# A change to a kernel

A Trainium2 kernel in raw Bass. Each change is traced through the code before it is run; then its result is given, and at the end why.

## The inputs

From the reference program:

~~~python
kernel_name = 'mk_decoder_preln_d1_seqx_r4_0c82c5'
~~~

The reference program's inputs, by name, type and shape:

~~~text
x: float32 [16, 128, 256]
ctx_1024: float32 [16, 128, 256]
mask_1x1xSxS2_bk0: bool [1, 1, 128, 128]
L0_attn_W_Q: float32 [16, 64, 256]
L0_attn_b_Q: float32 [16, 64]
L0_attn_W_K: float32 [16, 64, 256]
L0_attn_b_K: float32 [16, 64]
L0_attn_W_V: float32 [16, 64, 256]
L0_attn_b_V: float32 [16, 64]
L0_attn_W_O: float32 [16, 256, 64]
L0_attn_b_O: float32 [256]
L0_xattn_Wq: float32 [256, 256]
L0_xattn_bq: float32 [256]
L0_xattn_Wk: float32 [256, 256]
L0_xattn_bk: float32 [256]
L0_xattn_Wv: float32 [256, 256]
L0_xattn_bv: float32 [256]
L0_xattn_Wo: float32 [256, 256]
L0_xattn_bo: float32 [256]
L0_ffn_gate_w: float32 [8, 256]
L0_ffn_gate_b: float32 [8]
L0_ffn_rms_w: float32 [8]
L0_ffn_w1: float32 [8, 256, 512]
L0_ffn_b1: float32 [8, 512]
L0_ffn_w2: float32 [8, 512, 256]
L0_ffn_b2: float32 [8, 256]
~~~

## The kernel

This version passes the check below. Parts that the changes do not touch are left out, as marked.

~~~python
from collections import namedtuple
from contextlib import ExitStack
import concourse.bass as bass
# ... lines 4 to 9 stand in the diff
AX = mybir.AxisListType
P = 128
D = 256
KD = D // P
GROUPS = 4
TILES = 4
GT = TILES * P
QUADS = 16
PERIOD = QUADS
# ... lines 19 to 21 left out
EXPERTS, HID = 8, 512
MCH = EXPERTS * HID // P
EARLY = 9
PIECE = 512
# ... lines 26 to 30 left out
BQ2, BV2, B1 = 24, 26, 28
BK2 = B1 + MCH
NBIAS = BK2 + 2
Count = namedtuple("Count", "credit per")
def nth(count, ph, g, i):
    return count.credit + GROUPS * sum(count.per[:ph]) + g * count.per[ph] + i + 1
# ... lines 37 to 39 left out
SPLIT = Count(0, (8, 2, 0))
SPLIT_F2 = Count(2, (8, 2, 0))
# ... lines 42 to 48 left out
OPROJ = Count(2, (8, 2, 0))
# ... lines 50 to 52 left out
MSTEP = Count(0, (0, 0, MCH))
MSTEP_F2 = Count(2, (0, 0, MCH))
MSTEP_F4 = Count(4, (0, 0, MCH))
# ... lines 56 to 68 left out
def ring(ph, g, n):
    return (QUADS * (GROUPS * ph + g) + n) % RING
def build(nc, x, ctxT, mask, pieces, gateT, biases, rows, out):
    with ExitStack() as ctx:
        def sb(name, shape, dt):
            return ctx.enter_context(nc.sbuf_tensor(name, shape, dt))
        def bank(name):
            return ctx.enter_context(nc.psum_tensor(name, [P, 512], F32))
        def sem(name):
            return ctx.enter_context(nc.semaphore(name))
        arena = sb("arena", [P, MCH * 2 * PIECE], F32R)
# ... lines 80 to 94 left out
        AT = region(2048).rearrange("p (r s c) -> p r s c", r=2, s=2)
        assert work == MCH * 2 * PIECE
        KS = arena[0:96, 4096:12288].rearrange("p (r u h t) -> p r u h t", r=2, u=4, h=2)
        QS = arena[0:96, 12288:16384].rearrange("p (r u t) -> p r u t", r=2, u=4)
        PT = sb("PT", [P, 2, 2, 512], F32R)
        XT = sb("XT", [P, 2, KD, GT], F32R)
        qkv = sb("qkv", [P, 4096], F32)
        V = qkv[:, 0:2048].rearrange("p (r t h c) -> p r t h c", r=2, t=TILES, h=4)
        LT = qkv[0:2 * EXPERTS, 0:GT]
        K = qkv[:, 2048:3072].rearrange("p (r c) -> p r c", r=2)
        Q = qkv[:, 3072:4096].rearrange("p (r c) -> p r c", r=2)
        gate = sb("gate", [P, KD, 2, EXPERTS], F32R)
        probs = sb("probs", [P, RING, 512], F32)
        xs = sb("xs", [P, GROUPS * TILES, D], F32)
        xn = sb("xn", [P, TILES, D], F32)
        craw = sb("craw", [P, KD * GT], F32)
        yo = craw[:, :].rearrange("p (t d) -> p t d", t=TILES)
        wst = sb("wst", [P, 4, PIECE], F32)
        V2 = wst[:, :, :].rearrange("p t (u c) -> p t u c", u=8)
        ident = sb("ident", [P, P], F32)
        bias = sb("bias", [P, NBIAS], F32)
        rowc = sb("rowc", [P, 2 * D + 2 * EXPERTS], F32)
# ... lines 117 to 124 stand in the diff
        rinv = sb("rinv", [P, 4, 4], F32)
        st = sb("st", [P, TILES, 6], F32)
        mv = sb("mv", [P, TILES, 2], F32)
        ve = sb("ve", [P, TILES], F32)
        rstd = sb("rstd", [P, TILES], F32)
        shift = sb("shift", [P, TILES], F32)
        lg = sb("lg", [P, 5, TILES * EXPERTS], F32)
        gs = sb("gs", [P, 8, TILES], F32)
        oraw = sb("oraw", [P, 2, 512], F32)
        opart = sb("opart", [P, 512], F32)
        early = (craw[:, 0:PIECE], craw[:, PIECE:2 * PIECE], opart[:, :])
        b2raw = sb("b2raw", [EXPERTS, D], F32)
        b2half = sb("b2half", [EXPERTS, 2, D], F32R)
        ones = sb("ones", [P, P], F32R)
        stage = nc.dram_tensor("stage", (2, 2, P, GT), F32, kind="Internal").ap()
        A0, A1, S0, S1, T, O, Y0, Y1 = (bank(n) for n in ("A0", "A1", "S0", "S1", "T", "O", "Y0", "Y1"))
        S, Y = (S0, S1), (Y0, Y1)
        H = (A0, A1, S0, S1)
# ... lines 143 to 153 left out
        out_dma = sem("out_dma")
        ready = sem("ready")
        ready_v = sem("ready_v")
# ... lines 157 to 173 left out
        o_hi = sem("o_hi")
        o_lo = sem("o_lo")
        v_zero = sem("v_zero")
        oproj = sem("oproj")
# ... lines 178 to 190 left out
        y_read = sem("y_read")
# ... lines 192 to 204 left out
        lt_copy = sem("lt_copy")
        lg_ps = sem("lg_ps")
        lg_v = sem("lg_v")
        lg_a = sem("lg_a")
# ... lines 209 to 215 stand in the diff
        kq_in = [sem("kq_in0"), sem("kq_in1")]
        kq_first = sem("kq_first")
        k_first = [sem("k_first_hi"), sem("k_first_lo")]
        sp_gate = sem("sp_gate")
# ... lines 220 to 236 left out
        XT1 = ((3, 4), (2, 3))
        ALL = tuple(range(TILES))
        STATS1 = ({0: ALL}, {-6: ALL[:2], -5: ALL[2:]})
        STATS_PARTED = {-8: ALL[:2], -7: ALL[2:]}
# ... lines 241 to 247 stand in the diff
        HALF_AT = {0: 0, 4: 1}
        CROSS = ((0, 1), (0, 0), (1, 0), (1, 1))
        def opening(g):
            return isinstance(g, int) and g == 0
# ... lines 252 to 259 left out
        def steps(name, ph, g, v, lag=0):
            v -= lag
            ahead = ph == 2 or ph == 1 and g > 0
            if name == "exp":
# ... lines 264 to 269 left out
                return [(q,)] if 0 <= q < QUADS else []
            if name in ("quad", "cross", "even", "odd"):
# ... lines 272 to 274 left out
                return [(q,)] if wanted and 0 <= q < QUADS else []
            if name in ("qk", "v"):
# ... lines 277 to 283 left out
                if name == "qk" and isinstance(g, int) and g == 1 and v in KEYS_SECOND:
# ... lines 285 to 293 left out
            if name == "proj":
                q = v - SCORES[ph]
                if ph == 0:
                    return [(q // 2, (2 * (q % 2), 2 * (q % 2) + 1))] if 0 <= q < QUADS else []
                late = not (isinstance(g, int) and g == GROUPS - 1)
                return {9: [(0, (0, 1))], 10: [(0, (2, 3))], 16 + late: [(1, (0, 1))],
                        17 + late: [(1, (2, 3))]}.get(q, [])
            if name == "bias":
                at = BIAS_AT[0 if ph == 0 else 1 if g < GROUPS - 1 else 2]
                return [(at.index(v + lag),)] if v + lag in at else []
            if name == "residual":
                at = QUADS - 1 if ph == 0 else RESIDUAL1[g == GROUPS - 1]
# ... lines 306 to 318 left out
                return [] if v not in tiles else [()] if name == "aggr" else [(tiles[v],)]
# ... lines 320 to 324 left out
            if name == "aggr":
                second = ph == 1 and isinstance(g, int) and g == 1
# ... lines 327 to 343 left out
        def run(order, does, ph, g, earlier, slots=PERIOD, later=()):
            skip = SKIP if ph == 1 and opening(g) else 0
            for n in range(skip, slots):
# ... lines 347 to 353 left out
                for name, what, lags in order[kind if kind < len(order) else 0]:
                    for p, gg, v in [(*e, n - skip + (i + 1) * PERIOD) for i, e in reversed([*enumerate(earlier)])] \
                            + [(ph, g, n)] + [(*e, n - PERIOD + (SKIP if e == (1, 0) else 0)) for e in later]:
                        if p < 2 or name in ("stats", "aggr", "norm", "xt0", "xt1"):
# ... lines 358 to 376 left out
        LEAD = len(FIRST_EXPERTS)
        UP_AHEAD = {5: (0,), 8: (1,), 11: (2,), 12: (3,), 14: (4,), 16: (5,)}
        GELU_AHEAD = (0, 1)
        LOW_AHEAD = (0, 1)
        def last_part(ph, g):
# ... lines 382 to 387 stand in the diff
            return V2[:, 2 * job:2 * job + 2, :, :].rearrange(
                "p t u (h c) -> p (t u) h c", h=4)[:, :, 0:4:3, :]
        def bank1(g, i):
            return (A0, A1)[(i + (g == 0)) % 2]
        def v2_raw(g, job):
# ... lines 393 to 416 left out
        def acc_v(g, job):
            if opening(g) and job == 1:
                return O[:, 0:D]
            return A1[:, D:2 * D] if opening(g) and job == 3 else A1[:, 0:D]
# ... lines 421 to 450 left out
        DVE_ORDER = (
            (("inverse", "odd", (0, 0)), ("probs", "odd", (1, 0)), ("xp", "xp_out", (0, 0)),
             ("qk", "q_out", (0, 0)), ("max", "even", (0, 0)), ("out", "odd", (1, 0)),
             ("inverse", "even", (0, 0)), ("out_low", "odd", (1, 0)), ("residual", "residual", (3, 6)),
             ("stats", "stats", (0, 0)), ("aggr", "aggr", (0, 0)), ("norm", "norm", (0, 0))),
            (("probs", "cross", (0, 4)), ("inverse", "cross", (0, 2)), ("out", "cross", (0, 5)),
             ("max", "cross", (0, 0)), ("xt1", "xt1_out", (0, 0)),
             ("qk", "q_out", (0, 0)), ("xt0", "xt0_out", (0, 0)), ("stats", "stats", (0, 0)),
             ("aggr", "aggr", (0, 0)), ("norm", "norm", (0, -1)), ("residual", "residual", (3, 6))),
            (("xt1", "xt1_out", (0, 0)), ("qk", "q_out", (0, 0)),
             ("stats", "stats", (0, 0)), ("aggr", "aggr", (0, 0)), ("norm", "norm", (0, 0)),
             ("xt0", "xt0_out", (0, 0))),
            (("inverse", "cross", (0, 2)), ("out", "cross", (0, 5)), ("probs", "cross", (0, 4)),
             ("max", "cross", (0, 0)), ("qk", "q_out", (0, 0)),
             ("residual", "residual", (3, 6)), ("stats", "stats", (0, 0)), ("aggr", "aggr", (0, 0)),
             ("norm", "norm", (0, -1))),
            (("probs", "odd", (1, 0)), ("out", "odd", (1, 0)), ("out_low", "odd", (1, 0)),
             ("max", "cross", (0, 0)), ("stats", "stats", (0, 0))),
            (("max", "even", (0, 0)), ("qk", "q_out", (0, 0)), ("inverse", "even", (0, 0))),
            (("probs", "odd", (1, 0)), ("max", "even", (0, 0)), ("out", "odd", (1, 0)),
             ("inverse", "even", (0, 0)), ("out_low", "odd", (1, 0)), ("stats", "stats", (0, 0))),
# ... lines 472 to 478 stand in the diff
             ("ctx", "ctx", (0, 0))),
            (("aggr", "aggr", (0, 0)),),
            (("normalise", "quad", (1, 2)), ("out_hi", "cross", (0, 5)), ("out_low", "cross", (0, 6)),
             ("bias", "bias", (3, 6)), ("ctx", "ctx", (0, 0)), ("aggr", "aggr", (0, 0))),
# ... lines 483 to 488 left out
        def _(sp):
            def tokens(g):
                sp.dma_start(xs[:, TILES * g:TILES * (g + 1), :], x[g]).then_inc(x_in, 16)
            def context(g):
                sp.dma_start(craw[:, :].rearrange("p (k t) -> p k t", k=KD),
                             ctxT[g]).then_inc(c_in, 16)
            for t in range(2):
                sp.dma_start(xs[:, t:t + 1, :], x[0][:, t:t + 1, :]).then_inc(x_tile[t], 16)
            for i in range(4):
                sp.dma_start(wst[:, i, :], pieces[w_piece(i)]).then_inc(w_in[i], 16)
            for j in range(4, N1 + N2):
                weight_ready(sp, j - 4)
                sp.dma_start(wst[:, j % 4, :], pieces[w_piece(j)]).then_inc(w_in[j % 4], 16)
                if 6 <= j < 5 + GROUPS:
                    tokens(j - 5)
                if j == 10:
                    context(0)
            def first_experts():
                sp.wait_ge(c_lo, nth(CTX, 1, GROUPS - 1, 0))
                for m in range(3):
                    sp.dma_start(raw_expert(m), pieces[N1 + N2 + m]).then_inc(w_in[m], 16)
            def experts(g):
                for j in range(4):
                    m = 4 * g + j
                    if isinstance(g, int) and m < 3:
                        continue
                    if isinstance(g, int) and m == EARLY:
                        sp.wait_ge(pv_ps, nth(SLOT_F2, 1, GROUPS - 1, QUADS - 1))
                    if not isinstance(g, int) or m >= EARLY:
                        sp.wait_ge(e_split, m - 3)
                    elif m >= 3:
                        sp.wait_ge(e_split, m - 2)
                    sp.dma_start(raw_expert(m) if isinstance(g, int) else wst[:, j, :],
                                 pieces[N1 + N2 + m]).then_inc(w_in[j], 16)
            def stack_free(g, r):
                if opening(g):
                    if r:
                        sp.wait_ge(oproj, nth(OPROJ, 0, GROUPS - 1, CHUNKS1 - 1))
                    else:
                        sp.wait_ge(k_zero, 2)
                        sp.wait_ge(qk_ps, nth(QK, 0, GROUPS - 1, 15))
                else:
                    sp.wait_ge(scores_ps, nth(SLOT, 1, g, 8 * r + 7 - QUADS))
            def stage_keys(g, r):
                sp.wait_ge(qk_lo, nth(QK_F1, 1, g, CROSS.index((r, 1))))
                if g > 0:
                    sp.wait_ge(*((kq_in[1], KQ_IN[1] * g) if r else (kq_first, KQ_FIRST * g)))
                for s in range(2):
                    sp.dma_start(stage[r, s], KP[:, r, s, :].bitcast(F32)).then_inc(k_staged[r], 16)
            def stack_keys(g, r):
                if g == 0 and r == 1:
                    sp.wait_ge(k_zero, 4)
                else:
                    stack_free(g, r)
                sp.wait_ge(k_staged[r], keys_staged(r, g + 1))
                for i, s in enumerate((0, 1, 0)):
                    for h in range(2):
                        sp.dma_start(KS[32 * i + 16 * h:32 * i + 16 * h + 16, r, :, h, :].bitcast(F32),
                                     stage[r, s].rearrange("(u h d) t -> h d u t", h=2, d=DH2)[h]
                                     ).then_inc(kq_in[1] if r else kq_first, 16)
            def queries(g, r, us, i, s):
                sp.wait_ge((qk_hi, qk_lo)[s], nth((QK_HI, QK_F1)[s], 1, g, CROSS.index((r, 0))))
                for u in us:
                    sp.dma_start(QS[32 * i:32 * i + 32, r, u, :].bitcast(F32),
# ... lines 553 to 558 left out
            def first_keys(s):
                sp.wait_ge((qk_hi, qk_lo)[s], nth((QK_HI, QK_F1)[s], 1, 0, 0))
                sp.dma_start(stage[0, s], KP[:, 0, s, :].bitcast(F32)).then_inc(k_first[s], 16)
            def first_stack(i, s):
                sp.wait_ge(k_first[s], 16)
                for h in range(2):
                    sp.dma_start(KS[32 * i + 16 * h:32 * i + 16 * h + 16, 0, :, h, :].bitcast(F32),
                                 stage[0, s].rearrange("(u h d) t -> h d u t", h=2, d=DH2)[h]
                                 ).then_inc(kq_first, 16)
            for g in range(GROUPS):
                if g + 1 < GROUPS:
                    sp.wait_ge(c_lo, nth(CTX, 1, g, 0))
# ... lines 571 to 593 left out
                    stage_keys(g, 1)
                    stack_queries(g, 1, PAIRS, ((2, 1),))
                    stack_keys(g, 1)
            for g in range(4):
                experts(g)
# ... lines 599 to 608 stand in the diff
                for i, (a, b) in enumerate(((0, 0), (0, 1), (1, 0))):
                    mm = pe.matmul(acc, lhs[a], rhs[b], start=first and i == 0,
                                   stop=last and i == 2, skip_group_check=shared)
                return mm
            def tokens_done(ph, g, k):
# ... lines 614 to 617 left out
            def bank_free(g, i):
                if g > 0 and i == 0:
                    pe.wait_ge(v_lo, nth(VJ_F1, 1, g - 1, g == 1))
                elif g == 0 and i == 0:
                    pe.wait_ge(v_lo, nth(VJ_F1, 0, GROUPS - 1, 15))
                    pe.wait_ge(xp_lo, xpe(1, g, 3))
                elif g == 0 and i == 1:
                    pe.wait_ge(qk_lo, nth(QK_F1, 0, GROUPS - 1, 15))
                elif g > 0 and i < 3:
# ... lines 627 to 629 left out
            def project_qk(ph, g, job, halves):
# ... lines 631 to 650 left out
                for k in halves:
                    if ph == 0 and opening(g) and job == 0:
                        tokens_done(ph, g, k)
                    mm = three(bank[:, :], [piece(i, s, k, col, col + P) for s in (0, 1)],
                               [src[:, s, k, :] for s in (0, 1)], k == 0, k == KD - 1)
                if 1 in halves:
                    mm.then_inc(qk_ps, 1)
            def project_v(ph, g, job, halves):
                if ph == 0:
                    if opening(g) and job == 2:
                        pe.wait_ge(v_lo, nth(VJ_F1, ph, g, 0))
                    elif not (opening(g) and job < 4):
# ... lines 663 to 669 left out
                else:
# ... lines 671 to 674 left out
                    tiles = [(2 * job + h, bank1(g, 4 + job)[:, h * D:(h + 1) * D]) for h in halves]
                weight_ready(pe, w_order(i) - 1)
                for t, acc in tiles:
                    for k in range(KD):
                        mm = three(acc,
                                   [src[:, s, k, t * P:(t + 1) * P] for s in (0, 1)],
                                   [piece(i, s, k, 0, D) for s in (0, 1)],
                                   k == 0, k == KD - 1)
                if 1 in halves:
                    mm.then_inc(v_ps, 1)
            def scores(ph, g, n):
# ... lines 686 to 689 left out
                    pe.wait_ge(kq_first, KQ_FIRST * (g + 1))
                elif n in (4, 8):
                    pe.wait_ge(kq_in[n // 8], KQ_IN[n // 8] * (g + 1))
                if n == 0 and opening(g):
# ... lines 694 to 700 stand in the diff
                    b = n % 4
                    acc, at = S[n % 2][:, 256 * j:256 * (j + 1)], slice(b * P, (b + 1) * P)
                    r, u = n // 8, n % 8 // 4 * 2 + j
                    mm = pe.matmul(acc.rearrange("p (h c) -> p h c", h=2), QS[:, r, u, at],
                                   KS[:, r, u, :, at], start=False, stop=True, skip_group_check=True)
                mm.then_inc(scores_ps, 1)
            def chunk_scores(g, c):
                pe.wait_ge(qk_lo, nth(QK_F1, 0, g, 2 * c + 1))
                pe.wait_ge(exped, nth(SLOT_F2, 0, g, 2 * c - 1))
                for b in range(TILES):
                    at = slice(b * P, (b + 1) * P)
                    for h in range(2):
                        rows_ = slice(h * DH1, (h + 1) * DH1)
                        mm = pe.matmul(S[h][:, at], Q[rows_, c % 2, at], K[rows_, c % 2, at],
                                       start=True, stop=True)
                        if b == TILES - 1:
                            mm.then_inc(scores_ps, 1)
            def transpose_probs(ph, g, n):
                pe.wait_ge(normed, nth(SLOT, ph, g, n))
                pe.wait_ge(pt_lo, nth(SLOT_F1, ph, g, n - 1))
                for u in range(4):
                    mm = pe.transpose(T[:, u * P:(u + 1) * P], probs[:, ring(ph, g, n), u * P:(u + 1) * P],
                                      ident[:, :])
                mm.then_inc(pt_ps, 1)
            def probs_v(ph, g, n):
                if n % 2 == 0:
                    return
                pe.wait_ge(pt_lo, nth(SLOT_F1, ph, g, n))
# ... lines 729 to 735 stand in the diff
                if n in (1, 3):
                    pe.wait_ge(v_lo, nth(VJ_F1, ph, g, n // 2))
                for m in (n - 1, n):
                    r, i, b = m // 8, m % 8 // 4, m % 4
                    for u in range(4):
                        mm = pe.matmul(O[32 * u:32 * u + 32, b * P:(b + 1) * P],
# ... lines 742 to 744 left out
                    mm.then_inc(pv_ps, 1)
            def chunk_v(g, c):
                if c % 2 == 0:
                    pe.wait_ge(v_lo, nth(VJ_F1, 0, g, 2 * c + 3))
                pe.wait_ge(o_lo, nth(SPLIT_F2, 0, g, c - 1))
                for b in range(TILES):
                    for h in range(2):
                        mm = pe.matmul(O[h * DH1:(h + 1) * DH1, b * P:(b + 1) * P],
# ... lines 753 to 755 left out
                        if b == TILES - 1:
                            mm.then_inc(pv_ps, 1)
            def project_out(ph, g, c, tiles):
                chunks = CHUNKS1 if ph == 0 else 2
                pe.wait_ge(o_lo, nth(SPLIT_F2, ph, g, c))
                i, k = (4 * (c // 2) + 3, c % 2) if ph == 0 else (N1 + 3, c)
                if c == 0:
                    if ph == 0 and opening(g):
                        pe.wait_ge(b2_sum, 1)
                    pe.wait_ge(y_read, nth(GRP_F1, ph, g, -1))
                weight_ready(pe, w_order(i) - 1)
                for t in tiles:
                    mm = three(Y[t // 2][:, (t % 2) * D:(t % 2 + 1) * D],
                               [AT[:, c % 2, s, t * P:(t + 1) * P] for s in (0, 1)],
                               [piece(i, s, k, 0, D) for s in (0, 1)],
                               c == 0 and t % 2 == 0, c == chunks - 1, True)
                if tiles[-1] == TILES - 1:
                    mm.then_inc(oproj, 1)
            def transpose_tokens(ph, g, banks, free, halves=range(KD)):
# ... lines 775 to 777 left out
                for k in halves:
                    if free[k]:
                        pe.wait_ge(*free[k])
                    for t in range(TILES):
# ... lines 782 to 786 left out
                        mm = pe.transpose(banks[k][:, t * P:(t + 1) * P], xn[:, t, k * P:(k + 1) * P],
                                          ident[:, :])
                    mm.then_inc(xt_ps, 1)
            def transpose_part(ph, g, i):
# ... lines 791 to 793 left out
                for j in range(2):
                    t, k = i // 2 * 2 + j, i % 2
                    mm = pe.transpose(A1[:, D + j * P:D + (j + 1) * P], xn[:, t, k * P:(k + 1) * P],
                                      ident[:, :])
                mm.then_inc(xp_ps, 1)
            def transpose_group(ph, g, k):
                if ph == 0 and opening(g):
                    free = (None, None)
                elif ph == 1 and g > 0:
# ... lines 803 to 810 left out
            def sum_b2(ph, g, n):
                if ph == 0 and opening(g) and n == 8:
                    pe.wait_ge(b2_split, 2)
                    for i in range(2):
                        mm = pe.matmul(Y0[:, 0:D], ones[0:EXPERTS, :], b2half[:, i, :], start=i == 0, stop=i == 1)
                    mm.then_inc(b2_ps, 1)
# ... lines 817 to 819 left out
            def up(g, m):
# ... lines 821 to 824 left out
                for k in range(KD):
                    mm = three(H[m % 4][:, :], [arena[:, m * 2 * PIECE + s * PIECE + k * P:
                                                      m * 2 * PIECE + s * PIECE + (k + 1) * P]
                                                for s in (0, 1)],
                               [XT[:, s, k, :] for s in (0, 1)], k == 0, k == KD - 1)
                mm.then_inc(f1_ps, 1)
            def down(g, m):
# ... lines 832 to 844 stand in the diff
                for i, (k, s) in enumerate(((0, 0), (0, 1), (1, 0), (1, 1))):
                    mm = pe.matmul(T[0:2 * EXPERTS, :], gate[:, k, :, :].rearrange("p s e -> p (s e)"),
                                   XT[:, s, k, :], start=i == 0, stop=i == 3)
                mm.then_inc(lt_ps, 1)
            def logits_back(g):
                pe.wait_ge(lt_copy, g + 1)
                pe.sem_inc(pe_gate, 1)
                for t in range(TILES):
                    mm = pe.transpose(T[:, t * 2 * EXPERTS:(t + 1) * 2 * EXPERTS], LT[:, t * P:(t + 1) * P],
                                      ident[0:2 * EXPERTS, 0:2 * EXPERTS])
                mm.then_inc(lg_ps, 1)
            def between_slots(ph, g, n):
                sum_b2(ph, g, n)
                if ph == 2:
                    if n == 16:
                        pe.wait_ge(pt_lo, nth(SLOT_F1, 1, GROUPS - 1, QUADS - 1))
# ... lines 861 to 863 left out
                    for m in UP_AHEAD.get(n, ()):
                        if m in (2, 3):
                            pe.wait_ge(exped, nth(SLOT_F2, 1, GROUPS - 1, QUADS - 4 + m))
# ... lines 867 to 874 left out
            def experts(g):
                first = isinstance(g, int) and g == 0
                last = isinstance(g, int) and g == GROUPS - 1
                lag = 4 if first else 2
                for m in range(6 if first else 0, MCH + lag):
                    if m == MCH - 1 and not last:
                        transpose_tokens(2, g + 1, (T, O), ((lg_v, g * LGV + 1), None))
                    if m < MCH:
# ... lines 883 to 897 left out
        def _(act):
            for t in range(2, TILES):
                act.dma_start(xs[:, t:t + 1, :], x[0][:, t:t + 1, :]).then_inc(x_tile[t], 16)
            act.dma_start(bias[:, :], biases).then_inc(b_in, 16)
            act.dma_start(rowc[:, :], rows[0:1, 0:2 * D + 2 * EXPERTS].to_broadcast(
                [P, 2 * D + 2 * EXPERTS])).then_inc(b_in, 16)
# ... lines 904 to 912 left out
            def part_hi(ph, g, i):
# ... lines 914 to 919 left out
                act.activation(tokens_t(ph, g)[:, 0, k, cols], A1[:, D:2 * D], ACT.Copy).then_inc(xp_hi, 1)
# ... lines 921 to 926 left out
            def qk_evac(ph, g, job):
                if ph == 0:
# ... lines 929 to 932 left out
                    act.activation(K[:, c % 2, :], bank_qk(ph, g, job)[:, :], ACT.Identity,
                                   bias=bias[:, BK1 + c:BK1 + c + 1]).then_inc(qk_lo, 1)
# ... lines 935 to 948 left out
                act.activation((KP if is_k else QP)[:, c, 0, :], bank[:, :], ACT.Identity,
                               bias=bias[:, col:col + 1]).then_inc(qk_hi, 1)
            def v_evac(ph, g, job):
# ... lines 952 to 958 left out
                else:
                    if g == 0:
                        act.wait_ge(v_zero, 1)
                    else:
                        act.wait_ge(pv_ps, nth(SLOT_F2, ph, g - 1, QUADS - 3 + 2 * job))
# ... lines 964 to 966 left out
            def normalise(ph, g, tiles):
# ... lines 968 to 974 left out
                for t in tiles:
                    last = act.activation(xn[:, t, :], xs[:, g * TILES + t, :], ACT.Identity,
                                          bias=shift[:, t:t + 1], scale=rstd[:, t:t + 1])
                if tiles[-1] == TILES - 1:
                    last.then_inc(ln_x, 1)
            def exp_probs(ph, g, n):
# ... lines 981 to 983 left out
                for u in range(4):
                    last = act.activation(probs[:, ring(ph, g, n), u * P:(u + 1) * P],
                                          S[n % 2][:, u * P:(u + 1) * P], ACT.Exp,
                                          bias=nm[:, n % 4, u:u + 1], accum_out=rsum[:, n % 4, u:u + 1])
                last.then_inc(exped, 1)
# ... lines 989 to 991 left out
            def bias_sum(ph, g):
                act.wait_ge(b2_ps, 1)
                act.activation(b2sum[:, :], Y0[:, 0:D], ACT.Copy).then_inc(b2_sum, 1)
# ... lines 995 to 998 left out
            def hidden(g, m):
                act.wait_ge(f1_ps, nth(MSTEP, 2, g, m))
                act.wait_ge(h_lo, nth(MSTEP_F4, 2, g, m - 4))
                if isinstance(g, int) and g == 0 and m < 4:
                    act.wait_ge(pv_ps, nth(SLOT_F2, 1, GROUPS - 1, QUADS - RING + m))
                act.activation(hid(m), H[m % 4][:, :], ACT.Gelu,
                               bias=bias[:, B1 + m:B1 + m + 1]).then_inc(act_done, 1)
# ... lines 1006 to 1008 left out
            def weights(ph, g, n):
# ... lines 1010 to 1014 left out
                if last_part(ph, g) and (ph, n) in FIRST_EXPERTS:
                    m = FIRST_EXPERTS.index((ph, n))
                    if m == 4:
                        act.wait_ge(scores_ps, nth(SLOT, 1, GROUPS - 1, QUADS - 1))
# ... lines 1019 to 1028 left out
            def experts(g):
                last = isinstance(g, int) and g == GROUPS - 1
# ... lines 1031 to 1050 left out
        def _(dve):
            def sub_lo(out_, src, hi, sem_):
                dve.tensor_tensor(out_, src, hi.bitcast(F32), ALU.subtract).then_inc(sem_, 1)
# ... lines 1054 to 1058 left out
            def ln_finish(ph, g):
                dve.wait_ge(ln_stat, nth(LNST, ph, g, TILES - 1))
                dve.sem_inc(dve_gate, 1)
                for t in range(TILES):
                    last = dve.bn_aggr(mv[:, t, :], st[:, t, :])
                last.then_inc(ln_aggr, 1)
                dve.wait_ge(ln_aggr, nth(GRP, ph, g, 0))
                dve.tensor_scalar(ve[:, :], mv[:, :, 1], LN_EPS, None, ALU.add).then_inc(ln_var, 1)
            def ln_apply(ph, g, tiles):
                if tiles[0] == 0:
                    dve.wait_ge(ln_rstd, nth(GRP, ph, g, 0))
                if shifted(ph, g):
                    if tiles[0] == 0:
                        dve.scalar_tensor_tensor(shift[:, :], mv[:, :, 0], -1.0, rstd[:, :], ALU.mult,
                                                 ALU.mult).then_inc(ln_shift, 1)
# ... lines 1074 to 1076 left out
                elif not (ph == 0 and g == 0):
                    dve.wait_ge(xt_ps, xte(0, 0, KD - 1) if ph == 0 else xte(ph, g, -1))
                for t in tiles:
                    tile_ = g * TILES + t
                    src = xs[:, tile_, :] if isinstance(tile_, int) else \
                        xs[:, bass.ds(tile_, 1), :].rearrange("p a d -> p (a d)")
                    last = dve.tensor_scalar(xn[:, t, :], src, mv[:, t, 0:1], rstd[:, t:t + 1],
                                             ALU.subtract, ALU.mult)
                    if ph == 0 and opening(g) and t < TILES - 1:
                        last.then_inc(ln_tile, 1)
                if tiles[-1] == TILES - 1:
                    last.then_inc(ln_x, 1)
            def tokens_lo(ph, g, banks, halves=range(KD)):
                for k in halves:
                    dve.wait_ge(xt_hi, xte(ph, g, k))
                    to = tokens_t(ph, g)
                    last = dve.tensor_tensor(to[:, 1, k, :], banks[k][:, :], to[:, 0, k, :].bitcast(F32),
                                             ALU.subtract)
                    last.then_inc(xt_lo, 1)
            def part_lo(ph, g, i):
                cols, k, to = slice(i // 2 * D, i // 2 * D + D), i % 2, tokens_t(ph, g)
                dve.wait_ge(xp_hi, xpe(ph, g, i))
                dve.wait_ge(v_lo, nth(VJ_F1, 0, g - 1 if ph == 0 else GROUPS - 1, 11 + i))
                sub_lo(to[:, 1, k, cols], A1[:, D:2 * D], to[:, 0, k, cols], xp_lo)
            def weight_lo(i):
# ... lines 1102 to 1104 left out
                dve.scalar_tensor_tensor(arena[:, at + PIECE:at + 2 * PIECE],
                                         wst[:, (w_order(i) - 1) % 4, :], scale,
                                         arena[:, at:at + PIECE].bitcast(F32), ALU.mult,
                                         ALU.subtract).then_inc(w_split, 1)
            def qk_low(ph, g, job):
                if ph == 0:
# ... lines 1111 to 1114 left out
                    dve.tensor_scalar(Q[:, c % 2, :], bank_qk(ph, g, job)[:, :], bias[:, BQ1 + c:BQ1 + c + 1],
                                      None, ALU.add).then_inc(qk_lo, 1)
                    return
                (c, is_k), bank = CROSS[job], bank1(g, job)
                dve.wait_ge(qk_hi, nth(QK_HI, ph, g, job))
                to, col = KP if is_k else QP, (BK2 if is_k else BQ2) + c
                dve.scalar_tensor_tensor(to[:, c, 1, :], bank[:, :], bias[:, col:col + 1],
                                         to[:, c, 0, :].bitcast(F32), ALU.add, ALU.subtract).then_inc(qk_lo, 1)
            def constants():
# ... lines 1124 to 1130 stand in the diff
                    dve.wait_ge(scores_ps, nth(SLOT, ph, g, n))
                    s3 = S[n % 2][:, :].rearrange("p (u c) -> p u c", u=4)
                    dve.tensor_reduce(nm[:, n % 4, :], s3, axis=AX.X, op=ALU.max, negate=True
                                      ).then_inc(maxed, 1)
            def row_inverse(ph, g, n):
# ... lines 1136 to 1139 left out
                dve.tensor_copy(probs[:, ring(ph, g, n), :], T[:, :]).then_inc(pt_lo, 1)
            def out_sum(ph, g, n):
                if ph == 0:
                    c = n // 2
                    dve.wait_ge(pv_ps, nth(SLOT_F2, ph, g, n))
# ... lines 1145 to 1158 stand in the diff
                    dve.wait_ge(pv_ps, nth(SLOT_F2, ph, g, n))
                    dve.wait_ge(o_lo, nth(SPLIT_F2, ph, g, r - 2))
                    dve.tensor_scalar(oraw[:, r, :], O[:, :], bias[:, BV2 + r:BV2 + r + 1],
                                      None, ALU.add).then_inc(o_sum, 1)
            def out_low(ph, g, n):
                c = n // 2
                dve.wait_ge(o_hi, nth(SPLIT, ph, g, c))
                dve.scalar_tensor_tensor(AT[:, c % 2, 1, :], O[:, :], bias[:, BV1 + c:BV1 + c + 1],
                                         AT[:, c % 2, 0, :].bitcast(F32), ALU.add, ALU.subtract
                                         ).then_inc(o_lo, 1)
            def add_residual(ph, g, halves):
                dve.wait_ge(oproj, nth(OPROJ, ph, g, OPROJ.per[ph] - 1))
                dve.wait_ge(x_biased, nth(GRP, ph, g, 0))
                for j in halves:
                    at = g * TILES + 2 * j
                    dst = xs[:, bass.ds(at, 2), :] if not isinstance(at, int) else xs[:, at:at + 2, :]
                    last = dve.tensor_tensor(dst, Y[j][:, :].rearrange("p (t d) -> p t d", t=2), dst,
                                             ALU.add)
                if 1 in halves:
                    last.then_inc(y_read, 1)
            def stats(ph, g, tiles):
# ... lines 1180 to 1182 left out
                elif ph > 0:
                    if ph == 1:
                        dve.wait_ge(y_read, nth(GRP_F1, 0, g, 0))
                    else:
                        dve.wait_ge(y_read, nth(GRP_F1, 1, g, 0))
                    dve.sem_inc(dve_gate, 1)
# ... lines 1189 to 1221 left out
            def gating(g, step):
# ... lines 1223 to 1226 left out
                def row(i):
                    return rowc[:, 2 * D + i * EXPERTS:2 * D + (i + 1) * EXPERTS].unsqueeze(1) \
                        .to_broadcast([P, TILES, EXPERTS])
                def col(i):
                    return gs[:, i, :].unsqueeze(2).to_broadcast([P, TILES, EXPERTS])
                if step == 0:
                    dve.wait_ge(lg_ps, g + 1)
                    t4 = T[:, 0:TILES * 2 * EXPERTS].rearrange("p (t s e) -> p t s e", t=TILES, s=2)
                    dve.tensor_tensor(l3(4), t4[:, :, 0, :], row(0), ALU.add).then_inc(lg_a, 1)
                    dve.wait_ge(lg_a, g + 1)
                    dve.tensor_tensor(l3(0), t4[:, :, 1, :], l3(4), ALU.add).then_inc(lg_v, 1)
                elif step == 1:
                    after(1)
                    dve.tensor_tensor(lg[:, 1, :], lg[:, 0, :], lg[:, 0, :], ALU.mult).then_inc(lg_v, 1)
                elif step == 2:
                    after(2)
                    dve.tensor_reduce(gs[:, 0, :], l3(1), axis=AX.X, op=ALU.add).then_inc(lg_v, 1)
                elif step == 3:
                    after(3)
                    dve.tensor_scalar(gs[:, 1, :], gs[:, 0, :], 1.0 / EXPERTS, F32_EPS, ALU.mult,
                                      ALU.add).then_inc(lg_v, 1)
                elif step == 4:
                    dve.wait_ge(lg_pow, g + 1)
                    dve.tensor_tensor(l3(1), l3(0), col(2), ALU.mult).then_inc(lg_v, 1)
                elif step == 5:
                    after(5)
                    dve.tensor_tensor(l3(2), l3(1), row(1), ALU.mult).then_inc(lg_v, 1)
                elif step == 6:
                    after(6)
                    dve.tensor_reduce(gs[:, 3, :], l3(2), axis=AX.X, op=ALU.max).then_inc(lg_v, 1)
                elif step == 7:
                    after(7)
                    dve.tensor_tensor(l3(3), l3(2), col(3), ALU.subtract).then_inc(lg_v, 1)
                elif step == 8:
                    dve.wait_ge(lg_exp, g + 1)
                    dve.tensor_reduce(gs[:, 4, :], l3(4), axis=AX.X, op=ALU.add).then_inc(lg_v, 1)
                elif step == 9:
                    after(9)
                    dve.reciprocal(gs[:, 5, :], gs[:, 4, :]).then_inc(lg_v, 1)
                elif step == 10:
                    after(10)
                    dve.tensor_scalar(gs[:, 6, :], gs[:, 5, :], 1e-6, None, ALU.add).then_inc(lg_v, 1)
                elif step == 11:
                    after(11)
                    dve.reciprocal(gs[:, 3, :], gs[:, 6, :]).then_inc(lg_v, 1)
                elif step == 12:
                    after(12)
                    dve.tensor_tensor(gs[:, 7, :], gs[:, 5, :], gs[:, 3, :], ALU.mult).then_inc(ng_done, 1)
            def tokens(g, t):
                at = g * TILES + t
                return xs[:, at, :] if isinstance(at, int) else \
                    xs[:, bass.ds(at, 1), :].rearrange("p a d -> p (a d)")
            def gate_bias(g, t):
                if t == 0:
                    dve.wait_ge(ng_done, g + 1)
                    if isinstance(g, int) and g == 0:
                        dve.wait_ge(b2_sum, 1)
                last = dve.scalar_tensor_tensor(tokens(g, t), b2sum[:, :], gs[:, 7, t:t + 1], tokens(g, t),
                                                ALU.mult, ALU.add)
                if t == TILES - 1:
# ... lines 1287 to 1305 stand in the diff
                    if not (isinstance(g, int) and g == 0 and m in LOW_AHEAD):
                        hidden_lo(g, m)
                    if isinstance(g, int) and g == 0 and m + LEAD < MCH:
                        if m == 0:
                            dve.wait_ge(e_split, LEAD)
# ... lines 1311 to 1315 left out
                    if m >= MCH - TILES:
                        gate_bias(g, m - MCH + TILES)
                    if not last:
                        if 20 <= m < 24:
                            if m == 20:
                                dve.wait_ge(y_read, nth(GRP_F1, 1, g + 1, 0))
                                dve.sem_inc(dve_gate, 1)
# ... lines 1323 to 1327 left out
                if not last:
                    tokens_lo(2, g + 1, (T, O))
# ... lines 1330 to 1335 left out
        def _(pool):
            for s, c in ((pt_ps, 4), (exped, 2), (pv_ps, 2), (pt_lo, 1), (o_sum, 1), (o_lo, 2), (oproj, 2),
                         (qk_lo, 1), (v_lo, 1), (y_read, 1), (act_done, 4), (h_lo, 4), (f2_ps, 2)):
                pool.sem_inc(s, c)
            pool.memset(ones[:, :].bitcast(F32), 1.0).then_inc(warm, 1)
            pool.memset(ident[:, :], 0.0).then_inc(ready, 1)
            pool.wait_ge(ready, 1)
            pool.affine_select(out=ident[:, :], in_=ident[:, :], compare_op=ALU.not_equal, fill=1.0,
                               base=0, pattern=[[-1, P]], channel_multiplier=1).then_inc(ready, 1)
            def split_b2():
# ... lines 1346 to 1348 left out
                pool.tensor_tensor(b2half[:, 1, :], b2raw[:, :], b2half[:, 0, :].bitcast(F32),
                                   ALU.subtract).then_inc(b2_split, 1)
            def weight_low(i):
# ... lines 1352 to 1354 left out
                pool.tensor_tensor(arena[:, at + PIECE:at + 2 * PIECE], raw,
                                   arena[:, at:at + PIECE].bitcast(F32), ALU.subtract).then_inc(w_low, 1)
            def inv_sqrt(ph, g):
                if ph == 0 and isinstance(g, int) and g == 0:
                    pool.wait_ge(ready_v, 1)
                pool.wait_ge(ln_var, nth(GRP, ph, g, 0))
                pool.tensor_tensor(rstd[:, :], ve[:, :], mhalf[:, :], ALU.pow).then_inc(ln_rstd, 1)
            def normalise(ph, g, n):
                pool.wait_ge(inverted, nth(SLOT, ph, g, n))
                p3 = probs[:, ring(ph, g, n), :].rearrange("p (u c) -> p u c", u=4)
# ... lines 1365 to 1378 stand in the diff
                                       ALU.subtract).then_inc(o_lo, 1)
            def out_bias(ph, g, part):
                if part == 0:
                    pool.wait_ge(ln_x, nth(GRP, ph, g, 0))
                    pool.sem_inc(pool_gate, 1)
                at = g * TILES + 2 * part
                dst = xs[:, at:at + 2, :] if isinstance(at, int) else xs[:, bass.ds(at, 2), :]
                add = pool.tensor_tensor(dst, dst, rowc[:, ph * D:(ph + 1) * D].unsqueeze(1)
                                         .to_broadcast([P, 2, D]), ALU.add)
                if part == 1:
                    add.then_inc(x_biased, 1)
            def split_context(ph, g, to, part):
# ... lines 1391 to 1405 left out
                rest = pool.tensor_tensor(lo, raw, hi.bitcast(F32), ALU.subtract)
                if part == 3:
                    rest.then_inc(c_lo, 1)
            def blank_keys(half):
                if half == 0:
                    pool.wait_ge(oproj, nth(OPROJ, 0, GROUPS - 1, 5))
                at = 8192 + 2048 * half
                pool.memset(arena[:, at:at + 2048].bitcast(F32), 0.0).then_inc(k_zero, 1)
            def expert_low(m):
                at = m * 2 * PIECE
                pool.wait_ge(e_hi, m + 1)
                pool.tensor_tensor(arena[:, at + PIECE:at + 2 * PIECE], raw_expert(m),
                                   arena[:, at:at + PIECE].bitcast(F32), ALU.subtract).then_inc(e_split, 1)
            def once(ph, g, n):
# ... lines 1420 to 1427 left out
                if ph == 1 and opening(g) and n - SKIP in (2, 3):
                    pool.wait_ge(oproj, nth(OPROJ, 0, GROUPS - 1, 3))
# ... lines 1430 to 1441 left out
                if (ph, n) == (0, 1) and opening(g):
                    pool.wait_ge(b_in, 64)
                    for at, w, dh in ((BQ1, 8, DH1), (BQ2, 2, DH2)):
                        pool.tensor_scalar(bias[:, at:at + w], bias[:, at:at + w], dh ** -0.5, None,
                                           ALU.mult).then_inc(ready_b, 1)
# ... lines 1447 to 1449 left out
            def inv_rms(g):
                pool.wait_ge(lg_v, g * LGV + 4)
                pool.tensor_tensor(gs[:, 2, :], gs[:, 1, :], mhalf[:, :], ALU.pow).then_inc(lg_pow, 1)
# ... lines 1453 to 1501 left out
~~~

## The check

Each version is built for the chip and then run in the instruction-level simulator with its race detector on. The run must end, and the outputs must be finite and agree with the reference within bounds. A version can fail by a data race, a semaphore race, a deadlock, NaN or inf, wrong values, a read of memory that it has not written, or a refusal by the build. The simulator fills memory that was never written with NaN and refuses most reads of bytes that still belong to an earlier tile. The race detector takes semaphore waits and drains, with what follows from them, as order. Queue order serves between TensorE's matmuls and transposes, except in the row-tile case below; on another engine it does not order a compute instruction's write after an earlier compute instruction's read, whatever the distance. It also counts as data races, when nothing orders them, two engines on one PSUM bank and 32-partition quadrant, reads included; two matmuls from different row tiles of one tiling mode into one bank and quadrant; and two Pool instructions in which different Q7 cores both read or both write the same 16 partitions, the cores being counted from each operand's start partition. A wait on an engine's compute instruction covers its earlier compute instructions. Most reads of SBUF or PSUM bytes last written under another tensor's name are refused, padding included.

## Change 1, to the kernel above

~~~diff
--- before.py
+++ after.py
@@ -4,6 +4,7 @@
 from concourse import mybir
 F32 = mybir.dt.float32
 F32R = mybir.dt.float32r
+BF16 = mybir.dt.bfloat16
 U8 = mybir.dt.uint8
 ALU = mybir.AluOpType
 ACT = mybir.ActivationFunctionType
@@ -117,8 +118,8 @@
         b2sum = sb("b2sum", [P, D], F32)
         gst = sb("gst", [P, KD * EXPERTS], F32)
         msk = sb("msk", [P, P], U8)
-        dropped = sb("dropped", [P, P], F32R)
-        identr = sb("identr", [P, P], F32R)
+        dropped = sb("dropped", [P, P], BF16)
+        ident16 = sb("ident16", [P, P], BF16)
         mhalf = sb("mhalf", [P, TILES], F32)
         nm = sb("nm", [P, 4, 4], F32)
         rsum = sb("rsum", [P, 4, 4], F32)
@@ -209,7 +210,7 @@
         lg_pow = sem("lg_pow")
         lg_exp = sem("lg_exp")
         fin = sem("fin")
-        y_half = sem("y_half")
+        y_part = sem("y_part")
         x_gated = sem("x_gated")
         k_zero = sem("k_zero")
         k_staged = [sem("k_staged0"), sem("k_staged1")]
@@ -241,7 +242,7 @@
         AGGR_PARTED = -6
         AGGR1 = (0, -4)
         NORM1 = ({1: ALL}, {-1: ALL[:2], 1: ALL[2:]})
-        NORM_PARTED = {-5: ALL[:2], -4: ALL[2:]}
+        NORM_PARTED = {-4: ALL[:2], -3: ALL[2:]}
         PARTS_AT = -1
         BIAS_AT = ((14, 17), (19, 21), (13, 14))
         RESIDUAL1 = (QUADS + 4, QUADS + 1)
@@ -382,6 +383,10 @@
             return ph == 2 or ph == 1 and g == GROUPS - 1
         def hid(m):
             return probs[:, ring(1, GROUPS - 1, QUADS - RING + m % 4), :]
+        def y_of(g, t):
+            if isinstance(g, int) and g == GROUPS - 1 and t == TILES - 1:
+                return O[:, 0:D]
+            return Y[t // 2][:, (t % 2) * D:(t % 2 + 1) * D]
         def raw_expert(m):
             return early[m % 3] if m < EARLY else wst[:, m % 4, :]
         def v2(job):
@@ -472,7 +477,7 @@
             (("inverse", "odd", (0, 0)), ("qk", "q_out", (0, 0)), ("stats", "stats", (0, 0))))
         POOL_ORDER = (
             (("normalise", "quad", (1, 2)), ("out_hi", "cross", (0, 5)), ("out_low", "cross", (0, 6)),
-             ("bias", "bias", (3, 6)), ("aggr", "aggr", (0, 0)),
+             ("bias", "bias", (3, 6)), ("aggr", "aggr", (1, 1)),
              ("ctx", "ctx", (0, 0))),
             (("normalise", "quad", (1, 2)), ("out_hi", "cross", (0, 5)), ("out_low", "cross", (0, 6)),
              ("bias", "bias", (3, 6)), ("aggr", "aggr", (0, 0)),
@@ -599,10 +604,10 @@
             with sp.Fori(4, MCH // 4) as g:
                 experts(g)
             for g in range(GROUPS):
-                for j in range(2):
+                for j, (a, b) in enumerate(((0, 2), (2, 4)) if g < GROUPS - 1 else ((0, 2), (2, 3), (3, 4))):
                     sp.wait_ge(fin, 2 * g + j + 1)
-                    sp.dma_start(out[g][:, 2 * j:2 * j + 2, :], yo[:, 2 * j:2 * j + 2, :]).then_inc(out_dma, 16)
-            sp.wait_ge(out_dma, GROUPS * 32)
+                    sp.dma_start(out[g][:, a:b, :], yo[:, a:b, :]).then_inc(out_dma, 16)
+            sp.wait_ge(out_dma, GROUPS * 32 + 16)
         @block.tensor
         def _(pe):
             def three(acc, lhs, rhs, first=True, last=True, shared=False):
@@ -694,7 +699,7 @@
                     pe.wait_ge(ready_v, 2)
                 pe.wait_ge(exped, nth(SLOT_F2, ph, g, n - 2))
                 pe.sem_inc(pe_gate, 1)
-                pe.matmul(S[n % 2][:, :].rearrange("p (u c) -> p u c", u=4), identr[:, :],
+                pe.matmul(S[n % 2][:, :].rearrange("p (u c) -> p u c", u=4), ident16[:, :],
                           dropped[:, :].unsqueeze(1).to_broadcast([P, 4, P]),
                           start=True, stop=True, skip_group_check=True)
                 for j in range(2):
@@ -729,7 +734,9 @@
                 if ph == 0:
                     chunk_v(g, n // 2)
                     return
-                if n % 8 == 1:
+                if n == 9 and g == GROUPS - 1:
+                    pe.wait_ge(o_lo, nth(SPLIT_F2, ph, g, 0))
+                elif n % 8 == 1:
                     pe.wait_ge(o_sum, nth(OUT_F1, ph, g, n // 8 - 1))
                 if g == 0 and n == 1:
                     pe.wait_ge(o_lo, nth(SPLIT_F2, 0, GROUPS - 1, CHUNKS1 - 1))
@@ -832,13 +839,14 @@
                 pe.wait_ge(h_lo, nth(MSTEP_F4, 2, g, m))
                 if m == 0:
                     pe.wait_ge(y_read, nth(GRP_F1, 2, g, -1))
+                last = isinstance(g, int) and g == GROUPS - 1
                 for t in range(TILES):
-                    mm = three(Y[t // 2][:, (t % 2) * D:(t % 2 + 1) * D],
+                    mm = three(y_of(g, t),
                                [PT[:, m % 2, s, t * P:(t + 1) * P] for s in (0, 1)],
                                [piece(m, s, 1, 0, D) for s in (0, 1)],
-                               m == 0 and t % 2 == 0, m == MCH - 1, True)
-                    if m == MCH - 1 and t == 1:
-                        mm.then_inc(y_half, 1)
+                               m == 0 and (t % 2 == 0 or last and t == TILES - 1), m == MCH - 1, True)
+                    if m == MCH - 1 and (t == 1 or last and t == 2):
+                        mm.then_inc(y_part, 1)
                 mm.then_inc(f2_ps, 1)
             def logits(g):
                 pe.wait_ge(xt_lo, xte(2, g, KD - 1))
@@ -1124,7 +1132,7 @@
                 dve.wait_ge(b_in, 64)
                 dve.wait_ge(ready, 2)
                 dve.tensor_scalar(dropped[:, :], msk[:, :], 0.0, MASKED, ALU.is_equal, ALU.mult)
-                dve.tensor_copy(identr[:, :], ident[:, :]).then_inc(ready_v, 1)
+                dve.tensor_copy(ident16[:, :], ident[:, :]).then_inc(ready_v, 1)
             dve.memset(mhalf[:, :], -0.5).then_inc(ready_v, 1)
             def row_max(ph, g, quad):
                 for n in (quad, quad + 1) if ph == 0 else (quad,):
@@ -1145,14 +1153,15 @@
                     dve.wait_ge(oproj, nth(OPROJ, ph, g, c - 2))
                     dve.tensor_scalar(AT[:, c % 2, 0, :], O[:, :], bias[:, BV1 + c:BV1 + c + 1],
                                       None, ALU.add).then_inc(o_hi, 1)
-                elif g == GROUPS - 1 and n == QUADS - 1:
+                elif g == GROUPS - 1 and n % 8 == 7:
+                    r = n // 8
                     dve.wait_ge(pv_ps, nth(SLOT_F2, ph, g, n))
-                    dve.wait_ge(oproj, nth(OPROJ, ph, g, -1))
-                    dve.tensor_scalar(AT[:, 1, 0, :], O[:, :], bias[:, BV2 + 1:BV2 + 2], None,
+                    dve.wait_ge(oproj, nth(OPROJ, ph, g, r - 2))
+                    dve.tensor_scalar(AT[:, r, 0, :], O[:, :], bias[:, BV2 + r:BV2 + r + 1], None,
                                       ALU.add).then_inc(o_hi, 1)
-                    dve.wait_ge(o_hi, nth(SPLIT, ph, g, 1))
-                    dve.scalar_tensor_tensor(AT[:, 1, 1, :], O[:, :], bias[:, BV2 + 1:BV2 + 2],
-                                             AT[:, 1, 0, :].bitcast(F32), ALU.add, ALU.subtract
+                    dve.wait_ge(o_hi, nth(SPLIT, ph, g, r))
+                    dve.scalar_tensor_tensor(AT[:, r, 1, :], O[:, :], bias[:, BV2 + r:BV2 + r + 1],
+                                             AT[:, r, 0, :].bitcast(F32), ALU.add, ALU.subtract
                                              ).then_inc(o_lo, 1)
                 elif n % 8 == 7:
                     r = n // 8
@@ -1287,19 +1296,23 @@
                     last.then_inc(x_gated, 1)
             def finish(g):
                 dve.wait_ge(x_gated, g + 1)
-                for j in range(2):
-                    if j == 0:
-                        dve.wait_ge(y_half, g + 1)
-                    else:
+                final = isinstance(g, int) and g == GROUPS - 1
+                for t in range(TILES):
+                    if t == 0:
+                        dve.wait_ge(y_part, g + 1)
+                    elif t == 2 and final:
+                        dve.wait_ge(y_part, g + 2)
+                    elif t == (3 if final else 2):
                         dve.wait_ge(f2_ps, nth(MSTEP_F2, 2, g, MCH - 1))
-                    if not (isinstance(g, int) and g == 0):
+                    if t % 2 == 0 and not (isinstance(g, int) and g == 0):
                         dve.wait_ge(out_dma, g * 32)
-                    for t in (2 * j, 2 * j + 1):
-                        last = dve.scalar_tensor_tensor(yo[:, t, :], Y[j][:, (t % 2) * D:(t % 2 + 1) * D],
-                                                        gs[:, 7, t:t + 1], tokens(g, t), ALU.mult, ALU.add)
-                    last.then_inc(fin, 1)
-                dve.wait_ge(fin, 2 * g + 2)
-                dve.sem_inc(y_read, 1)
+                    done = dve.scalar_tensor_tensor(yo[:, t, :], y_of(g, t), gs[:, 7, t:t + 1], tokens(g, t),
+                                                    ALU.mult, ALU.add)
+                    if t % 2 or t == 2 and final:
+                        done.then_inc(fin, 1)
+                if not final:
+                    dve.wait_ge(fin, 2 * g + 2)
+                    dve.sem_inc(y_read, 1)
             def experts(g):
                 last = isinstance(g, int) and g == GROUPS - 1
                 for m in range(MCH):
@@ -1365,14 +1378,14 @@
                 pool.tensor_tensor(p3, p3, rinv[:, n % 4, :].unsqueeze(2).to_broadcast([P, 4, P]),
                                    ALU.mult).then_inc(normed, 1)
             def out_hi(ph, g, n):
-                if n % 8 == 7 and (g, n) != (GROUPS - 1, QUADS - 1):
+                if n % 8 == 7 and g < GROUPS - 1:
                     r = n // 8
                     pool.wait_ge(o_sum, nth(OUT_F1, ph, g, r))
                     pool.wait_ge(oproj, nth(OPROJ, ph, g, r - 2))
                     pool.sem_inc(pool_gate, 1)
                     pool.tensor_copy(AT[:, r, 0, :], oraw[:, r, :]).then_inc(o_hi, 1)
             def out_low(ph, g, n):
-                if n % 8 == 7 and (g, n) != (GROUPS - 1, QUADS - 1):
+                if n % 8 == 7 and g < GROUPS - 1:
                     r = n // 8
                     pool.wait_ge(o_hi, nth(SPLIT, ph, g, r))
                     pool.tensor_tensor(AT[:, r, 1, :], oraw[:, r, :], AT[:, r, 0, :].bitcast(F32),
~~~

### Trace

1. Hunks in order.
- `BF16` is added.
- `dropped` turns BF16; `identr` becomes `ident16`, BF16.
- `y_half` is renamed `y_part`.
- `NORM_PARTED` moves from slots -5/-4 to -4/-3.
- `y_of`: tile 3 of group 3 accumulates in `O[:, 0:D]` instead of `Y1[:, D:2D]`.
- `POOL_ORDER[0]`: the "aggr" lag goes from 0 to 1.
- SP stores: group 3 is stored in three DMAs; the final wait is 144.
- The mask matmul in `scores` uses `ident16`.
- `probs_v`: at g=3, n=9 the wait is on `o_lo` instead of `o_sum`.
- `down`: `y_of`, an extra `start`, an extra `y_part` increment.
- `constants` writes `ident16`.
- DVE `out_sum`: the direct split from `O` into `AT` now also covers g=3, n=7.
- `finish`: rewritten per tile; the last `y_read` increment is dropped.
- Pool `out_hi` and `out_low` skip all of g=3.

2. BF16 operands. The mask matmul now has both operands BF16 and an fp32 PSUM output, which is a plain bf16 matmul. `ident16` holds 0 and 1 exactly. It is written by `dve.tensor_copy(ident16, ident).then_inc(ready_v, 1)`, after `dropped` on the same engine, and PE waits `ready_v >= 2` (memset plus that copy). The value of `MASKED` is left out; bf16 rounding leaves a large negative number large. The later F32R matmuls use `start=False` onto bits that the `start=True` matmul set over all 512 columns. Both tensors shrink, so space is no concern.

3. Does `o_sum` lose an increment that someone still needs? Pool credits `o_sum` 1. Only the oraw branch increments it. Before: g=0..2 twice each, g=3 once (r=0). Now g=3 adds none, so the final value is 1+6 = 7. Printed waiters: Pool `out_hi` for g<3 (up to 7), and `probs_v` with `nth(OUT_F1, 1, g, n//8 - 1)`. At g=3, n=1 this is the increment of g=2, r=1, the value 7, which is reached. At g=3, n=9 the old wait for 8 is replaced by the `o_lo` branch. The definition of `OUT_F1` is left out; the printed waits are all reachable.

4. The new wait in `probs_v`. `nth(SPLIT_F2, 1, 3, 0)` = 2 + 4·8 + 3·2 + 0 + 1 = 41. `o_lo` history: credit 2, phase 0 brings it to 34, Pool g=0..2 brings it to 40, so 41 is the split of g=3, r=0. That is now the DVE `scalar_tensor_tensor` that reads `O`. PE overwrites `O` at n=9 only after it, and the wait covers the earlier DVE `tensor_scalar` read of `O`. The write-after-read on bank `O` is ordered by this line.

5. Two engines now increment `o_hi` and `o_lo` around the g=2/g=3 border. Pool gives `o_hi` 38 and `o_lo` 40 for g=2, r=1; DVE gives 39 and 41 for g=3, r=0. Can DVE's come first? DVE waits `oproj >= nth(OPROJ, 1, 3, -2)` = 2+32+6-2+1 = 39. `oproj` 39 is the projection g=2, c=0 (2+32+4+0+1). That projection waited `o_lo >= 39`, which is Pool's g=2, r=0 split only. So this wait alone does not put Pool's r=1 increments (38, 40) ahead of DVE's.

6. The other wait of that branch is `pv_ps` for g=3, n=7. It follows on PE whatever PE issued earlier. In `steps`, "proj" for g=2 (late=1) places c=1 at q=17 and 18, with q = v − lag − SCORES[1] (lag 6, as in DVE's "residual" row), and v = n+16 counted from group 3's start. That projection waits `o_lo >= nth(SPLIT_F2, 1, 2, 1)` = 40 and so falls at about slot SCORES[1]+7 or +8, counted from group 3's start. `probs_v(1, 3, 7)` lies at slot 7 plus the lag through scores, exp, normalise and transpose; DVE's "out" lag of 5 on "cross" puts it near slot SCORES[1]+12. PE therefore passes the wait for `o_lo` 40 before it issues the matmuls behind `pv_ps` of n=7. Pool's `o_lo` 40 followed its own wait on `o_hi` 38. Both Pool increments precede DVE's through PE. A second chain supports it: `transpose_probs(1,3,7)` waits `normed` from Pool, whose queue holds `out_low` of g=2, n=15 (v=21 plus offset) before normalise of later quads. `SCORES` and the PE order table are left out; the slots likely give this order.

7. `AT[:, 0]` written by DVE at g=3, r=0. Its last reader is projection g=2, c=0, covered by `oproj >= 39`. Its last writer, Pool at g=2, precedes that projection. For r=1 the wait is `nth(OPROJ,1,3,-1)` = 40, as before; `o_hi` wait `nth(SPLIT,1,3,1)` = 40 follows DVE's own 39 and 40. Deadlock? `oproj` 39 is the projection g=2, c=0, and projection g=3, c=0 waits `o_lo` 41, which depends only on PE work up to n=7.

8. Bank `O` in `down(3, m)`. Earlier users: `transpose_tokens(2, 3, (T, O))` on PE, the ACT high copy and DVE `tokens_lo(2, 3, (T, O))`, which waits `xt_hi` and increments `xt_lo`. Is the write at m=0 ordered after those reads? `down(3,0)` waits `y_read >= nth(GRP_F1,2,3,-1)`, raised by `finish(2)`, and `h_lo` from DVE `hidden_lo(3,0)`. DVE issues `tokens_lo(2, g+1)` at the end of `experts(2)`, before `experts(3)`, so the `h_lo` wait covers it. `logits(3)` also waits `xt_lo` at `KD - 1`. No transpose follows for g=3 (`not last`). At m=0, t=3 `start` is true, clearing only bank `O`; t=2 starts `Y1`. As the Trainium skill page "PSUM — Partial Sum Buffer" states, the clear covers just the bank of the output, so `Y1`'s sums survive.

9. `y_part`: groups 0..2 give 1, 2, 3; group 3 gives 4 after t=1 and 5 after t=2. `finish(3)` waits 4 at t=0, 5 at t=2, `f2_ps` at t=3. DVE reads `Y0` while PE writes `Y1`/`O`, and `Y1` while PE writes `O`: different banks. At t=3, m=31 one increment (`f2_ps`) sits on the last matmul, t=2 carries only `y_part`.

10. `fin`: two per group up to 6; g=3 gives 7 (t=1), 8 (t=2), 9 (t=3). SP waits 2·3+j+1 = 7, 8, 9 for ranges (0,2), (2,3), (3,4). DMAs: 6+3 = 9, 9·16 = 144 = 4·32+16. `out_dma >= 96` at t=0 means all six earlier stores have landed, since group 3's stores need `fin` 7. The same wait at t=2 is already met at exactly 96, in the position the old j=1 wait held. The dropped `y_read` increment follows the last `down` and has no printed waiter.

11. Schedule shift. Pool `inv_sqrt` moves one slot later, after `ln_var` from DVE "aggr" at -6; DVE norm waits `ln_rstd` and moves one slot later too. `PARTS_AT = -1` still lies after slot -3, so the norm still comes in an earlier slot than `transpose_part`. `out_bias` waits `ln_x` of its own group, long past. Which table the `AGGR1` groups take their Pool "aggr" from is resolved in left-out lines.

12. Weighing. No printed line leads to a fault. The riskiest new accesses are DVE's `o_hi`/`o_lo` increments at g=3, r=0, ordered through PE's `pe.wait_ge(o_lo, nth(SPLIT_F2, ph, g, c))` and `pv_ps`, and the `O` write in `down`, closed by the `h_lo` wait. The slot shift rests partly on hidden lines. The forecast is a pass.

Verdict before the run: it passes the check (chance of passing: 77 in 100).

### Result

The version passed the check.

## Why change 1 passed

A near version failed with a data race:

~~~text
PsumBankConflict: PSUM bank conflict (core 0): DVE READ(Y0) and the earlier PE WRITE(Y0) both use PSUM bank 6, partitions 0-31, and nothing orders them: the earlier instruction is PE instruction #3597 and engine DVE is only synchronized with PE instructions through #3594.
Prior Instruction I-5360 :  PE Matmult out=[dt.float32@Y0_set+256:[[512, 128], [1, 256]]] in=[dt.float32r@arena_set+32000:[[32768, 128], [1, 256]], dt.float32r@PT_set+1664:[[2048, 128], [1, 128]]] start_tensor_calc=False stop_tensor_calc=True tile_size=(128, 128) tile_position=(0, 0)  update:S[y_tile]++1
[cut]
~~~

From that version to this one (the hunks that bear on the fault; 2 others are left out):

~~~diff
--- before.py
+++ after.py
@@ -384,4 +384,8 @@
         def hid(m):
             return probs[:, ring(1, GROUPS - 1, QUADS - RING + m % 4), :]
+        def y_of(g, t):
+            if isinstance(g, int) and g == GROUPS - 1 and t == TILES - 1:
+                return O[:, 0:D]
+            return Y[t // 2][:, (t % 2) * D:(t % 2 + 1) * D]
         def raw_expert(m):
             return early[m % 3] if m < EARLY else wst[:, m % 4, :]
@@ -836,11 +840,12 @@
                 if m == 0:
                     pe.wait_ge(y_read, nth(GRP_F1, 2, g, -1))
+                last = isinstance(g, int) and g == GROUPS - 1
                 for t in range(TILES):
-                    mm = three(Y[t // 2][:, (t % 2) * D:(t % 2 + 1) * D],
+                    mm = three(y_of(g, t),
                                [PT[:, m % 2, s, t * P:(t + 1) * P] for s in (0, 1)],
                                [piece(m, s, 1, 0, D) for s in (0, 1)],
-                               m == 0 and t % 2 == 0, m == MCH - 1, True)
-                    if m == MCH - 1 and t < TILES - 1:
-                        mm.then_inc(y_tile, 1)
+                               m == 0 and (t % 2 == 0 or last and t == TILES - 1), m == MCH - 1, True)
+                    if m == MCH - 1 and (t == 1 or last and t == 2):
+                        mm.then_inc(y_part, 1)
                 mm.then_inc(f2_ps, 1)
             def logits(g):
@@ -1292,17 +1297,21 @@
             def finish(g):
                 dve.wait_ge(x_gated, g + 1)
-                if not (isinstance(g, int) and g == 0):
-                    dve.wait_ge(out_dma, g * 48)
+                final = isinstance(g, int) and g == GROUPS - 1
                 for t in range(TILES):
-                    if t < TILES - 1:
-                        dve.wait_ge(y_tile, g * (TILES - 1) + t + 1)
-                    else:
+                    if t == 0:
+                        dve.wait_ge(y_part, g + 1)
+                    elif t == 2 and final:
+                        dve.wait_ge(y_part, g + 2)
+                    elif t == (3 if final else 2):
                         dve.wait_ge(f2_ps, nth(MSTEP_F2, 2, g, MCH - 1))
-                    done = dve.scalar_tensor_tensor(yo[:, t, :], Y[t // 2][:, (t % 2) * D:(t % 2 + 1) * D],
-                                                    gs[:, 7, t:t + 1], tokens(g, t), ALU.mult, ALU.add)
-                    if t > 0:
+                    if t % 2 == 0 and not (isinstance(g, int) and g == 0):
+                        dve.wait_ge(out_dma, g * 32)
+                    done = dve.scalar_tensor_tensor(yo[:, t, :], y_of(g, t), gs[:, 7, t:t + 1], tokens(g, t),
+                                                    ALU.mult, ALU.add)
+                    if t % 2 or t == 2 and final:
                         done.then_inc(fin, 1)
-                dve.wait_ge(fin, 3 * g + 3)
-                dve.sem_inc(y_read, 1)
+                if not final:
+                    dve.wait_ge(fin, 2 * g + 2)
+                    dve.sem_inc(y_read, 1)
             def experts(g):
                 last = isinstance(g, int) and g == GROUPS - 1
~~~

The place most likely to break is `finish`, where DVE reads `Y0` and `Y1` while PE ends the last `down`. The message names the shared bank and partitions; the Trainium skill page "PSUM — Partial Sum Buffer" gives the rule: two engines on one bank and quadrant collide even on disjoint columns.

Tiles 0 and 1 share `Y0`; tiles 2 and 3 share `Y1`. The near version signalled per tile (`t < TILES - 1`), so tile 0 was released while PE still had `Y0[:, D:2D]` to write. The message fits: I-5360 writes `Y0_set+256` and updates `y_tile`, so it ends tile 1. #3597 lies three instructions past #3594, one call of `three`. The DVE side is cut; it is likely the read at t=0.

Here `if m == MCH - 1 and (t == 1 or last and t == 2)` signals only when a bank is finished, as `y_half` did before the change. Tile 2 is released early only in group 3, where `y_of` sends tile 3 to `O[:, 0:D]` with its own `start`. The other groups wait on `f2_ps`. In the near version tiles 2 and 3 would meet the same way on `Y1` (not run). The chip itself: not run.

The trace in hindsight. The forecast was right. Step 9 decided it: `y_part` values 4 and 5, and reads kept off the banks PE still writes. Step 12 ranked other accesses above this one.

Step 10 is false in "already met at exactly 96": `fin` 7 releases group 3's first store after t=1, so `out_dma` may stand anywhere from 96 to 112 at t=2. The wait was already passed at t=0.

Steps 6 and 7 rested on the left-out `SCORES` and PE order, step 8 on the left-out `hidden_lo`, step 11 on left-out lines of `steps`. The pass settles, for the simulator, the `o_hi`/`o_lo` handover, the `O` write and the slot shift.

To carry over. When a change releases PSUM results to another engine in finer pieces, map each piece to its bank and check that the increment waited on follows the last matmul into that bank and quadrant, not just into the columns being read.
